# A change to a kernel

A Trainium2 kernel in raw Bass. Each change is traced through the code before it is run; then its result is given, and at the end why.

## The inputs

From the reference program:

~~~python
kernel_name = 'mk_macaron_d1_jaxref_r8_0481f6'
_drawn_inputs = setup_inputs
def setup_inputs(seed: int=0):
    np.random.seed(seed)
    _w = jnp.asarray
    def _L0_attn_setup():
        import jax, jax.numpy as jnp
        import numpy as np
        key = jax.random.key(seed)
        ks = jax.random.split(key, 6)
        B_, S, D, N = (8, 512, 128, 16)
        return {'x': jax.random.normal(ks[0], (B_, S, D), dtype=jnp.float32), 'A': jax.random.normal(ks[1], (N, N), dtype=jnp.float32), 'B': jax.random.normal(ks[2], (D, N), dtype=jnp.float32), 'C': jax.random.normal(ks[3], (N, D), dtype=jnp.float32), 'W_out': jax.random.normal(ks[4], (D, D), dtype=jnp.float32) * 0.02, 'b_out': jax.random.normal(ks[5], (D,), dtype=jnp.float32) * 0.02}
    _L0_attn_in = _L0_attn_setup()
    def _L0_ffn_setup():
        import jax, jax.numpy as jnp
        import numpy as np
        D_IN, D_HID = (128, 512)
        def _ternary(key, shape):
            return jax.random.randint(key, shape, -1, 2).astype(jnp.float32)
        def _tlin(x, w, s):
            return jnp.einsum('bsi,oi->bso', x, w) * s
        key = jax.random.key(seed)
        ks = jax.random.split(key, 12)
        inv = lambda fan: 1.0 / np.sqrt(fan).astype(np.float32)
        return {'x': jax.random.normal(ks[0], (4, 256, D_IN), dtype=jnp.float32), 'w1_w': _ternary(ks[1], (D_HID, D_IN)), 'w1_s': jax.random.uniform(ks[2], (D_HID,), dtype=jnp.float32) * inv(D_IN), 'w2_w': _ternary(ks[3], (D_HID, D_IN)), 'w2_s': jax.random.uniform(ks[4], (D_HID,), dtype=jnp.float32) * inv(D_IN), 'h1_w': _ternary(ks[5], (D_HID, D_HID)), 'h1_s': jax.random.uniform(ks[6], (D_HID,), dtype=jnp.float32) * inv(D_HID), 'h2_w': _ternary(ks[7], (D_HID, D_HID)), 'h2_s': jax.random.uniform(ks[8], (D_HID,), dtype=jnp.float32) * inv(D_HID), 'w3_w': _ternary(ks[9], (D_IN, D_HID)), 'w3_s': jax.random.uniform(ks[10], (D_IN,), dtype=jnp.float32) * inv(D_HID)}
    _L0_ffn_in = _L0_ffn_setup()
    _d = {'L0_attn_x': _L0_attn_in['x'], 'L0_attn_A': _L0_attn_in['A'], 'L0_attn_B': _L0_attn_in['B'], 'L0_attn_C': _L0_attn_in['C'], 'L0_attn_W_out': _L0_attn_in['W_out'], 'L0_attn_b_out': _L0_attn_in['b_out'], 'L0_ffn_w1_w': _L0_ffn_in['w1_w'], 'L0_ffn_w1_s': _L0_ffn_in['w1_s'], 'L0_ffn_w2_w': _L0_ffn_in['w2_w'], 'L0_ffn_w2_s': _L0_ffn_in['w2_s'], 'L0_ffn_h1_w': _L0_ffn_in['h1_w'], 'L0_ffn_h1_s': _L0_ffn_in['h1_s'], 'L0_ffn_h2_w': _L0_ffn_in['h2_w'], 'L0_ffn_h2_s': _L0_ffn_in['h2_s'], 'L0_ffn_w3_w': _L0_ffn_in['w3_w'], 'L0_ffn_w3_s': _L0_ffn_in['w3_s']}
    _x0 = _d['L0_attn_x']
    _d['L0_attn_x'] = jax.random.normal(jax.random.fold_in(jax.random.key(seed), 1), (8, 512, 128), dtype=_x0.dtype)
    del _x0
    return _d
def setup_inputs(seed=0):
    import zlib
    import numpy as np
    out = dict(_drawn_inputs(seed))
    spreads = {}
    factors = {}
    for name, (base, spread) in spreads.items():
        noise = np.random.default_rng([zlib.crc32(name.encode()), seed]).standard_normal(out[name].shape)
        drawn = base * np.exp(spread * noise) if base else spread * noise
        out[name] = jnp.asarray(drawn.astype(out[name].dtype))
    for name, factor in factors.items():
        out[name] = (out[name] * factor).astype(out[name].dtype)
    return out
~~~

## The kernel

This version passes the check below. Parts that the changes do not touch are left out, as marked.

~~~python
from contextlib import ExitStack
import concourse.bass as bass
from concourse import mybir
F32 = mybir.dt.float32
F32R = mybir.dt.float32r
I32 = mybir.dt.int32
ALU = mybir.AluOpType
ACT = mybir.ActivationFunctionType
P = 128
SEQS = 8
LENGTH = 512
STATES = 16
BLOCKS = 8
ROUNDS = BLOCKS - 1
STEPS = LENGTH // BLOCKS
CHUNKS = 8
CSTEPS = STEPS // CHUNKS
HCOLS = CSTEPS * BLOCKS
N = SEQS * HCOLS
FIRST = 3
FIRST_PASS = CHUNKS - FIRST
HID = 512
KT = HID // P
QT = N // P
EPS = 1e-5
def wait(engine, sem, value):
    if isinstance(value, int) and value <= 0:
        return
    engine.wait_ge(sem, value)
def build(nc, xT, xtok, w1T, w2T, h1T, h2T, w3T, scales, AT, Bm, CTrep, WoutT, ident_d, mask_d, outT):
    with ExitStack() as ctx:
        def sb(name, shape, dt=F32):
            return ctx.enter_context(nc.sbuf_tensor(name, shape, dt))
        def bank(name):
            return ctx.enter_context(nc.psum_tensor(name, [P, N], F32))
        def sem(name):
            return ctx.enter_context(nc.semaphore(name))
        WCOLS = [HID, HID, KT * HID, KT * HID, KT * P]
        WOFF = [sum(WCOLS[:i]) for i in range(6)]
        HALF = KT * HID // 2
        PIECES = [(0, HID), (HID, HID)] + [(WOFF[2] + i * HALF, HALF) for i in range(4)] + [(WOFF[4], KT * P)]
# ... lines 42 to 76 left out
        epsc = sb("epsc", [P, QT])
        xnt_f = sb("xnt_f", [P, N])
        xnt_m = sb("xnt_m", [P, N])
        xn_hi = sb("xn_hi", [P, N], F32R)
# ... lines 81 to 92 left out
        w_ne = y1[:, :, :].rearrange("p k n -> p (k n)")
        y23 = sb("y23", [P, KT, N])
        y1_hi = sb("y1_hi", [P, KT, N], F32R)
        y1_lo = sb("y1_lo", [P, KT, N], F32R)
        y2_hi = sb("y2_hi", [P, KT, N], F32R)
        y2_lo = sb("y2_lo", [P, KT, N], F32R)
        y3_hi = sb("y3_hi", [P, KT, N], F32R)
        y3_lo = sb("y3_lo", [P, KT, N], F32R)
        F = [bank(f"F{i}") for i in range(5)]
        FR = bank("FR")
        MI = bank("MI")
        SC = bank("SC")
        B2 = [F[0], F[1], F[2], F[3]]
        B1 = [(F[4], F[0]), (F[1], F[2]), (F[4], F[0]), (F[2], F[3])]
        B1_LATE = [(F[4], F[3]), (F[0], FR), (F[1], F[2]), (F[4], F[3])]
        B3 = [F[3], FR, F[4], F[0]]
        B4 = F[1]
        ld_w = [sem(f"ld_w{i}") for i in range(len(PIECES))]
# ... lines 111 to 138 left out
        th_r = sem("th_r")
        u_r = sem("u_r")
        y1_r = sem("y1_r")
        y1_hi_r = sem("y1_hi_r")
# ... lines 143 to 147 left out
        l3_mm = sem("l3_mm")
        y3_hi_r = sem("y3_hi_r")
        y3_lo_dve = sem("y3_lo_dve")
        y3_lo_pool = sem("y3_lo_pool")
        l4_mm = sem("l4_mm")
# ... lines 153 to 170 left out
        def g_from_x2(g):
            return isinstance(g, int) and g >= CHUNKS
        def wtile(w, layer, k, m):
            width = P if layer == 4 else HID
            off = WOFF[layer] + k * width + m * P
            return w[:, off:off + P]
        def cols(t, c, width=N):
            return t[:, bass.ds(c * width, width)]
        def slot(c):
            return (c - FIRST) % CHUNKS if isinstance(c, int) else c - FIRST
        @block.tensor
        def _(pe):
            def split_mm(out, layer, k, m, hi, lo, first, last, gen):
                pairs = [(w_hi, hi), (w_hi, lo)] + ([(w_lo, hi), (w_lo, lo)] if gen else [])
                for i, (w, y) in enumerate(pairs):
                    mm = nc.tensor.matmul(out, wtile(w, layer, k, m), y, start=first and i == 0,
                                          stop=last and i == len(pairs) - 1)
                return mm
            def middle_tokens(mid, att):
                pe.wait_ge(l4_out, mid + 1)
                wait(pe, xb_r, mid)
                wait(pe, x2_r, att)
                for q in range(QT):
                    mm = nc.tensor.transpose(MI[:, q * P:(q + 1) * P], x1c[:, q * P:(q + 1) * P], ident[:, :])
                mm.then_inc(tok["m"], 1)
            def front_tokens(g):
                pe.wait_ge(x2_r, g + 1 - CHUNKS)
                wait(pe, xn_lo_r, g)
                wait(pe, y1_r, 4 * g - 2)
                for q in range(QT):
                    mm = nc.tensor.transpose(FR[:, q * P:(q + 1) * P], lnin[:, q * P:(q + 1) * P], ident[:, :])
                mm.then_inc(tok["f"], 1)
            def to_features(kind, src, bankt, g):
                pe.wait_ge(normed[kind], g + 1)
                if kind == "f":
                    wait(pe, xn_lo_r, g)
                    wait(pe, y1_r, 4 * g - 2)
                for q in range(QT):
                    mm = nc.tensor.transpose(bankt[:, q * P:(q + 1) * P], src[:, q * P:(q + 1) * P], ident[:, :])
                mm.then_inc(feat[kind], 1)
            def layer1(g, m, gen, late=False):
                if m == 0:
                    pe.wait_ge(xn_lo_r, g + 1)
                if late:
                    if m == 0:
                        wait(pe, y3_hi_r, 4 * g)
                    if m == 2:
                        wait(pe, l4_out, g)
                elif m == 0:
                    wait(pe, y2_hi_r, 4 * g - 3)
                    wait(pe, y3_hi_r, 4 * g - 5)
                elif m == 1:
                    wait(pe, y2_hi_r, 4 * g - 1)
                if m == (3 if late else 2):
                    pe.wait_ge(y1_r, 4 * g + 1)
                if m == 3 and not late:
                    pe.wait_ge(y1_r, 4 * g + 2)
                    wait(pe, y3_hi_r, 4 * g - 3)
                banks = (B1_LATE if late else B1)[m]
                split_mm(banks[0][:, :], 0, 0, m, xn_hi[:, :], xn_lo[:, :], True, True, gen)
                split_mm(banks[1][:, :], 1, 0, m, xn_hi[:, :], xn_lo[:, :], True, True, gen).then_inc(l1_mm, 1)
            def layer2(g, m, gen, beside=lambda k: None):
                if m == 0:
                    wait(pe, y3_hi_r, 4 * g)
                    pe.wait_ge(y1_r, 4 * g + 3)
                if m == 1:
                    wait(pe, l4_out, g)
                for k in range(KT):
                    if m == 0:
                        pe.wait_ge(y1_hi_r, 4 * g + k + 1)
                        pe.wait_ge(y1_lo_r, 4 * g + k + 1)
                    mm = split_mm(B2[m][:, :], 2, k, m, y1_hi[:, k, :], y1_lo[:, k, :], k == 0, k == KT - 1, gen)
                    if k == KT - 1:
                        mm.then_inc(l2_mm, 1)
                    beside(k)
            def layer3(g, m, gen, overlap, beside=lambda k: None):
                if overlap and m >= 2:
                    pe.wait_ge(y1_r, 4 * g + 7)
                for k in range(KT):
                    if m == 0:
                        if k == 0:
                            pe.wait_ge(y2_hi_r, 4 * g + 4)
                        pe.wait_ge(y2_lo_pool if k % 2 == 0 else y2_lo_dve, 2 * g + k // 2 + 1)
                    mm = split_mm(B3[m][:, :], 3, k, m, y2_hi[:, k, :], y2_lo[:, k, :], k == 0, k == KT - 1, gen)
                    if k == KT - 1:
                        mm.then_inc(l3_mm, 1)
                    beside(k)
            def layer4(g, gen):
                for k in range(KT):
                    pe.wait_ge(y3_hi_r, 4 * g + k + 1)
                    if k == 0:
                        pe.wait_ge(y3_lo_pool, g + 1)
                    else:
                        pe.wait_ge(y3_lo_dve, (KT - 1) * g + k)
                    mm = split_mm(B4[:, :], 4, k, 0, y3_hi[:, k, :], y3_lo[:, k, :], k == 0, k == KT - 1, gen)
                mm.then_inc(l4_mm, 1)
            def x_times_b(c):
                pe.wait_ge(xn2_r, c + 1)
                mm = nc.tensor.matmul(MI[:, :], b_rep[:, :, :].rearrange("p b n -> p (b n)"), xn2[:, :],
                                      start=True, stop=True)
                mm.then_inc(xb_mm, 1)
            def scan_step(n, c, t, xb_chunks=None):
                s = n * CSTEPS + t
                if t == 0:
                    if xb_chunks is not None:
                        pe.wait_ge(xb_r, xb_chunks)
                    wait(pe, step_h, s)
                    nc.tensor.matmul(SC[:, 0:HCOLS], ident[:, :], cols(xb_all, c, HCOLS), start=True, stop=False,
                                     skip_group_check=True)
                wait(pe, step_h, s)
                off = c * HCOLS + t * BLOCKS
                nc.tensor.matmul(SC[:, t * BLOCKS:(t + 1) * BLOCKS], a_blk[:, :], h_all[:, bass.ds(off, BLOCKS)],
                                 start=False, stop=t == CSTEPS - 1, skip_group_check=True).then_inc(step_mm, 1)
            def attention(gb, c):
                pe.wait_ge(spread, gb + 1)
                wait(pe, x2_r, gb)
                mm = nc.tensor.matmul(MI[:, :], cw_rep[:, :], h_wide[:, :, :].rearrange("p b s -> p (b s)"),
                                      start=True, stop=True)
                mm.then_inc(att_mm, 1)
            def early_turn(g, gen, mid, scan, att=None):
                def step(t):
                    if scan is not None:
                        if t == 0 and att is not None:
                            wait(pe, ends_r, 1)
                            wait(pe, cw_ready, 1)
                        scan_step(scan[0], scan[1], t, mid + 1)
                def tokens(k):
                    if k == 1 and mid is not None:
                        middle_tokens(mid, 0 if att is None else att)
                if g_from_x2(g + 1):
                    front_tokens(g + 1)
                else:
                    to_features("f", xnt_f, FR, g + 1)
                layer2(g, 0, gen, tokens)
                layer2(g, 1, gen)
                layer2(g, 2, gen)
                if g_from_x2(g + 1):
                    to_features("f", xnt_f, FR, g + 1)
                    layer2(g, 3, gen, lambda k: to_features("m", xnt_m, MI, mid) if k == 1 else None)
                    layer1(g + 1, 0, gen)
                    x_times_b(mid)
                else:
                    if mid is not None:
                        to_features("m", xnt_m, MI, mid)
                    layer2(g, 3, gen)
                    if mid is not None:
                        if isinstance(mid, int) and mid == 0:
                            pe.wait_ge(pool_set, 2)
                            pe.wait_ge(ld_ab, 16 * SEQS)
                        x_times_b(mid)
                    layer1(g + 1, 0, gen)
                layer1(g + 1, 1, gen)
                step(0)
                layer3(g, 0, gen, True, beside=lambda k: step(1) if k == 1 else None)
                step(2)
                layer1(g + 1, 2, gen)
                step(3)
                layer3(g, 1, gen, True, beside=lambda k: step(4) if k == 1 else None)
                step(5)
                layer3(g, 2, gen, True, beside=lambda k: step(6) if k == 1 else None)
                step(7)
                layer3(g, 3, gen, True)
                layer1(g + 1, 3, gen)
                if att is not None:
                    attention(att, att)
                layer4(g, gen)
            def turn(g, gen, nxt, scan):
                def step(t):
                    if scan is not None:
                        scan_step(scan[0], scan[1], t)
                if nxt:
                    front_tokens(g + 1)
                layer2(g, 0, gen)
                step(0)
                layer2(g, 1, gen)
                step(1)
                layer2(g, 2, gen)
                step(2)
                if nxt:
                    to_features("f", xnt_f, FR, g + 1)
                layer2(g, 3, gen)
                step(3)
                if nxt:
                    layer1(g + 1, 0, gen)
                    layer1(g + 1, 1, gen)
                step(4)
                layer3(g, 0, gen, nxt)
                step(5)
                if nxt:
                    layer1(g + 1, 2, gen)
                layer3(g, 1, gen, nxt)
                step(6)
                layer3(g, 2, gen, nxt)
                step(7)
                layer3(g, 3, gen, nxt)
                if nxt:
                    layer1(g + 1, 3, gen)
                if scan is not None:
                    attention(scan[0] - FIRST_PASS, scan[1])
                layer4(g, gen)
            def program(gen):
                pe.wait_ge(w_hi_ready, len(PIECES))
                for m in range(2, KT):
                    layer1(0, m, gen, late=True)
                if gen:
                    pe.wait_ge(w_lo_ready, 1)
                early_turn(0, gen, None, None)
                early_turn(1, gen, 0, (0, FIRST))
                with pe.Fori(2, FIRST_PASS + 1) as k:
                    early_turn(k, gen, k - 1, (k - 1, k - 1 + FIRST))
                early_turn(CHUNKS - 2, gen, CHUNKS - 3, (FIRST_PASS, 0), 0)
                early_turn(CHUNKS - 1, gen, CHUNKS - 2, (FIRST_PASS + 1, 1), 1)
                def round_(r):
                    gb = r * CHUNKS
                    n = gb + FIRST_PASS
                    if isinstance(r, int):
                        early_turn(CHUNKS, gen, CHUNKS - 1, (FIRST_PASS + 2, 2), 2)
                    else:
                        pe.wait_ge(ends_r, r + 1)
                        for t in range(CSTEPS):
                            scan_step(n, 0, t)
                        attention(gb, 0)
                        front_tokens(gb + CHUNKS)
                        for t in range(CSTEPS):
                            scan_step(n + 1, 1, t)
                        to_features("f", xnt_f, FR, gb + CHUNKS)
                        attention(gb + 1, 1)
                        for m in range(KT):
                            layer1(gb + CHUNKS, m, gen, late=True)
                        turn(gb + CHUNKS, gen, True, (n + 2, 2))
                    with pe.Fori(1, CHUNKS - 2) as k:
                        turn(gb + k + CHUNKS, gen, True, (n + k + 2, k + 2))
                    turn(gb + 2 * CHUNKS - 2, gen, True, None)
                    if isinstance(r, int):
                        pe.wait_ge(h_nes_r, 1)
                        nc.tensor.matmul(MI[0:1, 0:1], h_nes[:, :], ones[:, :], start=True, stop=True).then_inc(agree_mm, 1)
# ... lines 407 to 415 left out
            nc.tensor.matmul(MI[:, 0:P], ct[:, :], wout[:, :], start=True, stop=True).then_inc(cw_mm, 1)
            to_features("f", xnt_f, FR, 0)
            pe.wait_ge(w_hi_ready, 2)
            pe.wait_ge(w_lo1_ready, 1)
# ... lines 420 to 431 left out
        def _(dve):
            def statistics(kind, g, tile, st, mv):
                for q in range(QT):
                    i = nc.vector.bn_stats(st[:, q, :], tile[:, q * P:(q + 1) * P])
                i.then_inc(bns[kind], 1)
                dve.wait_ge(bns[kind], g + 1)
                nc.vector.memset(spare[:, :], 0.0)
                for q in range(QT):
                    i = nc.vector.bn_aggr(mv[:, q, :], st[:, q, :])
                i.then_inc(var[kind], 1)
            def first_stats(g):
                if isinstance(g, int) and g == 0:
                    dve.wait_ge(ld_x0, 16)
                else:
                    dve.wait_ge(ld_x, 16)
                statistics("f", g, cols(xt_all, g), st_f, mv_f)
            def front_stats(g):
                dve.wait_ge(tok["f"], g + 1 - CHUNKS)
                statistics("f", g, FR, st_f, mv_f)
            def middle_stats(mid):
                dve.wait_ge(tok["m"], mid + 1)
                statistics("m", mid, MI, st_m, mv_m)
            def normalise(kind, g, bankt, mv, rs, out):
                dve.wait_ge(rstd[kind], g + 1)
                wait(dve, feat[kind], g)
                for q in range(QT):
                    i = nc.vector.tensor_scalar(out[:, q * P:(q + 1) * P], bankt[:, q * P:(q + 1) * P],
                                                mv[:, q, 0:1], rs[:, q:q + 1], ALU.subtract, ALU.mult)
                i.then_inc(normed[kind], 1)
            def xn_low(g):
                dve.wait_ge(xn_hi_r, g + 1)
                nc.vector.tensor_tensor(xn_lo[:, :], FR[:, :], xn_hi[:, :].bitcast(F32), ALU.subtract).then_inc(xn_lo_r, 1)
            def layer1(g, m, late=False):
                banks = (B1_LATE if late else B1)[m]
                dve.wait_ge(th_r, 4 * g + m + 1)
                wait(dve, y1_r, 4 * g + m - 1)
                nc.vector.scalar_tensor_tensor(out=u[:, m % 2, :], in0=th[:, m % 2, :], scalar=1.0, in1=banks[0][:, :],
                                               op0=ALU.add, op1=ALU.mult).then_inc(u_r, 1)
                dve.wait_ge(u_r, 4 * g + m + 1)
                wait(dve, y1_lo_r, 4 * g - 3 + m)
                nc.vector.scalar_tensor_tensor(out=y1[:, m, :], in0=banks[1][:, :], scalar=s12h[:, m:m + 1],
                                               in1=u[:, m % 2, :], op0=ALU.mult, op1=ALU.mult).then_inc(y1_r, 1)
                if late:
                    return
                dve.wait_ge(y1_r, 4 * g + m + 1)
                wait(dve, l2_mm, 4 * g)
                nc.vector.tensor_copy(y1_hi[:, m, :], y1[:, m, :]).then_inc(y1_hi_r, 1)
            def low(g, k, hi_r, y, y_hi, y_lo, out_sem):
                dve.wait_ge(hi_r, 4 * g + k + 1)
                nc.vector.tensor_tensor(y_lo[:, k, :], y[:, k, :], y_hi[:, k, :].bitcast(F32), ALU.subtract).then_inc(out_sem, 1)
            def layer4(phase, g, c):
                dve.wait_ge(l4_mm, g + 1)
                if phase == 0:
                    dve.wait_ge(ld_xall, 16)
                    wait(dve, x1_saved, 16 * g)
                    wait(dve, tok["m"], g)
                    res, dst = cols(x_all, c), x1c[:, :]
                else:
                    gb = g - CHUNKS
                    dve.wait_ge(x2_saved, 16 * (gb + 1))
                    wait(dve, out_sem, 16 * gb)
                    res, dst = cols(x2_all, c), outb[:, :]
                nc.vector.scalar_tensor_tensor(out=dst, in0=B4[:, :], scalar=s3h[:, :], in1=res,
                                               op0=ALU.mult, op1=ALU.add).then_inc(l4_out, 1)
            def spread_states(gb, c):
                dve.wait_ge(step_h, (gb + FIRST_PASS + 1) * CSTEPS)
                wait(dve, att_mm, gb)
                states = h_all[:, bass.ds(c * HCOLS + BLOCKS, HCOLS)]
                nc.vector.tensor_tensor(h_wide[:, :, :], states.unsqueeze(1).broadcast_to([P, SEQS, HCOLS]),
                                        mask[:, :].unsqueeze(2).broadcast_to([P, SEQS, HCOLS]), ALU.mult).then_inc(spread, 1)
            def attention(gb, c):
                dve.wait_ge(att_mm, gb + 1)
                wait(dve, x2_saved, 16 * gb)
                wait(dve, tok["f"], gb)
                dve.wait_ge(x1_saved, 16 * min(slot(c) + 1, CHUNKS) if isinstance(c, int) else 16 * CHUNKS)
                nc.vector.scalar_tensor_tensor(out=lnin[:, :], in0=MI[:, :], scalar=sc[:, 4 * KT + 1:4 * KT + 2],
                                               in1=cols(x_all, slot(c)), op0=ALU.add, op1=ALU.add).then_inc(x2_r, 1)
            def own_xb(c):
                dve.wait_ge(xb_mm, c + 1)
                wait(dve, xb_r, c)
                nc.vector.tensor_tensor(xb_own[:, :, :], MI[:, :].rearrange("p (b s) -> p b s", b=SEQS),
                                        mask[:, :].unsqueeze(2).broadcast_to([P, SEQS, HCOLS]), ALU.mult).then_inc(xb_own_r, 1)
                dve.wait_ge(xb_own_r, c + 1)
                place = (c + FIRST) % CHUNKS if isinstance(c, int) else c + FIRST
                nc.vector.reduce_sum(cols(xb_all, place, HCOLS), xb_own[:, :, :].rearrange("p b s -> p s b"),
                                     axis=mybir.AxisListType.X).then_inc(xb_r, 1)
            def restart(r):
                dve.wait_ge(step_h, (r * CHUNKS + FIRST_PASS) * CSTEPS)
                nc.vector.tensor_copy(h_all[:, 1:BLOCKS], h_all[:, STEPS * BLOCKS:STEPS * BLOCKS + BLOCKS - 1]).then_inc(ends_r, 1)
            def early_turn(phase, k, g, mid, att=None):
                x2 = g_from_x2(g + 1)
                if x2:
                    front_stats(g + 1)
                else:
                    xn_low(g + 1)
                if mid is not None:
                    middle_stats(mid)
                ahead = not isinstance(g, int) or g + 2 < CHUNKS
                if ahead:
                    first_stats(g + 2)
                if att == 0:
                    restart(0)
                if x2:
                    normalise("f", g + 1, FR, mv_f, rs_f, xnt_f)
                if mid is not None:
                    normalise("m", mid, MI, mv_m, rs_m, xnt_m)
                if x2:
                    xn_low(g + 1)
                if ahead:
                    normalise("f", g + 2, cols(xt_all, g + 2), mv_f, rs_f, xnt_f)
                low(g, 1, y2_hi_r, y23, y2_hi, y2_lo, y2_lo_dve)
                if mid is not None:
                    own_xb(mid)
                low(g, 3, y2_hi_r, y23, y2_hi, y2_lo, y2_lo_dve)
                for m in range(KT - 1):
                    layer1(g + 1, m)
                low(g, 1, y3_hi_r, y23, y3_hi, y3_lo, y3_lo_dve)
                if att is not None:
                    spread_states(att, att)
                low(g, 2, y3_hi_r, y23, y3_hi, y3_lo, y3_lo_dve)
                low(g, 3, y3_hi_r, y23, y3_hi, y3_lo, y3_lo_dve)
                if att is not None:
                    attention(att, att)
                layer1(g + 1, KT - 1)
                layer4(phase, g, k)
            def turn(k, g, nxt, att):
                if nxt:
                    front_stats(g + 1)
                    normalise("f", g + 1, FR, mv_f, rs_f, xnt_f)
                low(g, 1, y2_hi_r, y23, y2_hi, y2_lo, y2_lo_dve)
                if nxt:
                    xn_low(g + 1)
                low(g, 3, y2_hi_r, y23, y2_hi, y2_lo, y2_lo_dve)
                if nxt:
                    for m in range(KT - 1):
                        layer1(g + 1, m)
                low(g, 1, y3_hi_r, y23, y3_hi, y3_lo, y3_lo_dve)
                low(g, 2, y3_hi_r, y23, y3_hi, y3_lo, y3_lo_dve)
                if att is not None:
                    spread_states(att[0], att[1])
                low(g, 3, y3_hi_r, y23, y3_hi, y3_lo, y3_lo_dve)
                if att is not None:
                    attention(att[0], att[1])
                if nxt:
                    layer1(g + 1, KT - 1)
                layer4(1, g, k)
            def count(i):
                off, width = PIECES[i]
                dve.wait_ge(w_hi_ready, i + 1)
                wait(dve, ne_ready, i - 1)
                nc.vector.scalar_tensor_tensor(out=w_ne[:, (i % 2) * HALF:(i % 2) * HALF + width],
                                               in0=w_raw[:, off:off + width], scalar=0.0,
                                               in1=w_hi[:, off:off + width].bitcast(F32), op0=ALU.add,
                                               op1=ALU.not_equal, accum_out=ne_cnt[:, i:i + 1]).then_inc(ne_ready, 1)
            nc.vector.memset(h_all[:, 0:BLOCKS], 0.0)
            nc.vector.memset(h_all[:, FIRST * HCOLS:FIRST * HCOLS + BLOCKS], 0.0)
            nc.vector.memset(ones[:, :], 1.0)
            nc.vector.memset(epsc[:, :], EPS)
            nc.vector.memset(mhalf[:, :], -0.5).then_inc(set_up, 1)
            first_stats(0)
            count(0)
            normalise("f", 0, cols(xt_all, 0), mv_f, rs_f, xnt_f)
            count(1)
            dve.wait_ge(ld_sc, 16)
            nc.vector.tensor_scalar(s1h[:, :], sc[:, 0:KT], 0.5, None, ALU.mult).then_inc(set_up, 1)
            nc.vector.tensor_scalar(s3h[:, :], sc[:, 4 * KT:4 * KT + 1], 0.5, None, ALU.mult).then_inc(set_up, 1)
            dve.wait_ge(set_up, 3)
            nc.vector.tensor_tensor(s12h[:, :], s1h[:, :], sc[:, KT:2 * KT], ALU.mult).then_inc(set_up, 1)
            dve.wait_ge(set_up, 4)
            count(2)
            xn_low(0)
            first_stats(1)
            normalise("f", 1, cols(xt_all, 1), mv_f, rs_f, xnt_f)
            for i in range(3, len(PIECES)):
                count(i)
            dve.wait_ge(ne_ready, len(PIECES))
            nc.vector.reduce_sum(ne_sum[:, :], ne_cnt[:, :], axis=mybir.AxisListType.X).then_inc(ne_ready, 1)
            dve.wait_ge(gen_mm, 1)
            nc.vector.tensor_scalar(general[:, :], SC[0:1, 0:1], 0.0, None, ALU.is_gt).then_inc(gen_ready, 1)
            for m in range(KT):
                layer1(0, m, late=True)
# ... lines 613 to 618 left out
            def round_(r):
                gb = r * CHUNKS
                if isinstance(r, int):
                    early_turn(1, 0, CHUNKS, CHUNKS - 1, 2)
                else:
                    restart(r)
                    spread_states(gb, 0)
                    attention(gb, 0)
                    front_stats(gb + CHUNKS)
                    normalise("f", gb + CHUNKS, FR, mv_f, rs_f, xnt_f)
                    xn_low(gb + CHUNKS)
                    spread_states(gb + 1, 1)
# ... lines 631 to 634 left out
                with dve.Fori(1, CHUNKS - 2) as k:
                    turn(k, gb + k + CHUNKS, True, (gb + k + 2, k + 2))
                if isinstance(r, int):
                    dve.wait_ge(step_h, (FIRST_PASS + CHUNKS) * CSTEPS)
                    nc.vector.tensor_tensor(h_ne[:, 1:BLOCKS], h_all[:, 1:BLOCKS],
# ... lines 640 to 643 left out
                turn(CHUNKS - 2, gb + 2 * CHUNKS - 2, True, None)
                if isinstance(r, int):
                    dve.wait_ge(agree_mm, 1)
                    nc.vector.tensor_scalar(again[:, :], MI[0:1, 0:1], 0.0, None, ALU.is_gt).then_inc(again_r, 1)
# ... lines 648 to 655 left out
        def _(act):
            def front(g):
                act.wait_ge(feat["f"], g + 1)
                wait(act, l1_mm, 4 * g)
                nc.scalar.copy(xn_hi[:, :], FR[:, :]).then_inc(xn_hi_r, 1)
            def layer1(g, m, banks=B1):
                act.wait_ge(l1_mm, 4 * g + m + 1)
                wait(act, u_r, 4 * g + m - 1)
                nc.scalar.activation(th[:, m % 2, :], banks[m][0][:, :], ACT.Tanh, scale=s1h[:, m:m + 1]).then_inc(th_r, 1)
            def y1_high(g, m):
                act.wait_ge(y1_r, 4 * g + m + 1)
                wait(act, l2_mm, 4 * g)
                nc.scalar.copy(y1_hi[:, m, :], y1[:, m, :]).then_inc(y1_hi_r, 1)
            def layer1_late(g, beside=lambda m: None):
                for m in range(KT):
                    layer1(g, m, B1_LATE)
                    beside(m)
                    if m:
                        y1_high(g, m - 1)
                y1_high(g, KT - 1)
            def gelu(g, m, mm, bankt, s, y_hi, y_read, next_mm, hi_r):
                act.wait_ge(mm, 4 * g + m + 1)
                wait(act, *y_read)
                nc.scalar.activation(y23[:, m, :], bankt[:, :], ACT.Gelu, scale=s)
                wait(act, *next_mm)
                nc.scalar.activation(y_hi[:, m, :], bankt[:, :], ACT.Gelu, scale=s).then_inc(hi_r, 1)
            def gelu2(g, m):
                gelu(g, m, l2_mm, B2[m], sc[:, 2 * KT + m:2 * KT + m + 1], y2_hi,
                     (y3_lo_pool, g) if m == 0 else (y3_lo_dve, (KT - 1) * (g - 1) + m), (l3_mm, 4 * g), y2_hi_r)
            def gelu3(g, m):
                gelu(g, m, l3_mm, B3[m], sc[:, 3 * KT + m:3 * KT + m + 1], y3_hi,
                     (y2_lo_pool if m % 2 == 0 else y2_lo_dve, 2 * g + m // 2 + 1), (l4_mm, g), y3_hi_r)
            def middle_copy(c):
                act.wait_ge(feat["m"], c + 1)
                nc.scalar.copy(xn2[:, :], MI[:, :]).then_inc(xn2_r, 1)
            def scan_step(n, c, t):
                act.wait_ge(step_mm, n * CSTEPS + t + 1)
                nc.scalar.activation(h_all[:, bass.ds(c * HCOLS + (t + 1) * BLOCKS, BLOCKS)],
                                     SC[:, t * BLOCKS:(t + 1) * BLOCKS], ACT.Tanh).then_inc(step_h, 1)
            def early_turn(g, mid, scan):
                x2 = g_from_x2(g + 1)
                def step(t):
                    if scan is not None:
                        scan_step(scan[0], scan[1], t)
                if not x2:
                    front(g + 1)
                gelu2(g, 0)
                gelu2(g, 1)
                if x2:
                    front(g + 1)
                gelu2(g, 2)
                if mid is not None:
                    middle_copy(mid)
                gelu2(g, 3)
                layer1(g + 1, 0)
                layer1(g + 1, 1)
                step(0)
                step(1)
                step(2)
                gelu3(g, 0)
                step(3)
                layer1(g + 1, 2)
                step(4)
                step(5)
                gelu3(g, 1)
                step(6)
                step(7)
                gelu3(g, 2)
                gelu3(g, 3)
                layer1(g + 1, 3)
            def turn(g, nxt, scan):
                def step(t):
                    if scan is not None:
                        scan_step(scan[0], scan[1], t)
                gelu2(g, 0)
                step(0)
                gelu2(g, 1)
                step(1)
                gelu2(g, 2)
                step(2)
                if nxt:
                    front(g + 1)
                gelu2(g, 3)
                step(3)
                if nxt:
                    layer1(g + 1, 0)
                    layer1(g + 1, 1)
                step(4)
                gelu3(g, 0)
                step(5)
                if nxt:
                    layer1(g + 1, 2)
                gelu3(g, 1)
                step(6)
                gelu3(g, 2)
                step(7)
                gelu3(g, 3)
                if nxt:
                    layer1(g + 1, 3)
            def hi_part(i):
                off, width = PIECES[i]
                act.wait_ge(ld_w[i], 16)
                nc.scalar.copy(w_hi[:, off:off + width], w_raw[:, off:off + width]).then_inc(w_hi_ready, 1)
            for i in range(2):
                hi_part(i)
            act.wait_ge(cw_mm, 1)
            nc.scalar.copy(cw_rep[:, :], MI[:, 0:P]).then_inc(cw_ready, 1)
            hi_part(2)
            front(0)
            for i in range(3, len(PIECES)):
                hi_part(i)
            act.wait_ge(ld_sc, 16)
            act.wait_ge(set_up, 4)
            layer1_late(0)
            early_turn(0, None, None)
            early_turn(1, 0, (0, FIRST))
            with act.Fori(2, FIRST_PASS + 1) as k:
                early_turn(k, k - 1, (k - 1, k - 1 + FIRST))
            early_turn(CHUNKS - 2, CHUNKS - 3, (FIRST_PASS, 0))
            early_turn(CHUNKS - 1, CHUNKS - 2, (FIRST_PASS + 1, 1))
            def round_(r):
                gb = r * CHUNKS
                n = gb + FIRST_PASS
                if isinstance(r, int):
                    early_turn(CHUNKS, CHUNKS - 1, (FIRST_PASS + 2, 2))
                else:
                    for t in range(CSTEPS):
                        scan_step(n, 0, t)
                    for t in range(CSTEPS):
                        scan_step(n + 1, 1, t)
                    front(gb + CHUNKS)
                    layer1_late(gb + CHUNKS)
                    turn(gb + CHUNKS, True, (n + 2, 2))
                with act.Fori(1, CHUNKS - 2) as k:
                    turn(gb + k + CHUNKS, True, (n + k + 2, k + 2))
# ... lines 791 to 799 left out
        def _(pool):
            def inverse_std(kind, g, mv, ve, rs):
                pool.wait_ge(var[kind], g + 1)
                pool.tensor_tensor(ve[:, :], mv[:, :, 1], epsc[:, :], ALU.add).then_inc(veps[kind], 1)
                pool.wait_ge(veps[kind], g + 1)
                wait(pool, normed[kind], g)
                pool.tensor_tensor(rs[:, :], ve[:, :], mhalf[:, :], ALU.pow).then_inc(rstd[kind], 1)
            def low(g, k, hi_r, per, y, y_hi, y_lo, out_sem, free):
                pool.wait_ge(hi_r, 4 * g + k + 1)
                wait(pool, *free)
                pool.tensor_tensor(y_lo[:, k, :], y[:, k, :], y_hi[:, k, :].bitcast(F32), ALU.subtract).then_inc(out_sem, 1)
            def layer1(g, ms=range(KT)):
                for m in ms:
                    low(g, m, y1_hi_r, 4, y1, y1_hi, y1_lo, y1_lo_r, (l2_mm, 4 * g))
            def early_turn(g, mid):
                x2 = g_from_x2(g + 1)
                if x2:
                    inverse_std("f", g + 1, mv_f, ve_f, rs_f)
                if mid is not None:
                    inverse_std("m", mid, mv_m, ve_m, rs_m)
                if not isinstance(g, int) or g + 2 < CHUNKS:
                    inverse_std("f", g + 2, mv_f, ve_f, rs_f)
                rest(g, True)
            def turn(g, nxt):
                if nxt:
                    inverse_std("f", g + 1, mv_f, ve_f, rs_f)
                rest(g, nxt)
            def rest(g, nxt):
                low(g, 0, y2_hi_r, 2, y23, y2_hi, y2_lo, y2_lo_pool, (l3_mm, 4 * g))
                low(g, 2, y2_hi_r, 2, y23, y2_hi, y2_lo, y2_lo_pool, (l3_mm, 4 * g))
                if nxt:
                    layer1(g + 1, range(1))
                low(g, 0, y3_hi_r, 2, y23, y3_hi, y3_lo, y3_lo_pool, (l4_mm, g))
                if nxt:
                    layer1(g + 1, range(1, KT))
            pool.memset(a_blk[:, :], 0.0).then_inc(pool_set, 1)
# ... lines 836 to 859 left out
            def round_(r):
                gb = r * CHUNKS
                if isinstance(r, int):
                    early_turn(CHUNKS, CHUNKS - 1)
                else:
                    inverse_std("f", gb + CHUNKS, mv_f, ve_f, rs_f)
                    layer1(gb + CHUNKS)
                    turn(gb + CHUNKS, True)
                with pool.Fori(1, CHUNKS - 2) as k:
                    turn(gb + k + CHUNKS, True)
                turn(gb + 2 * CHUNKS - 2, True)
                turn(gb + 2 * CHUNKS - 1, False)
# ... lines 872 to 878 left out
        def _(sp):
# ... lines 880 to 898 left out
            def save_x1(k):
                sp.wait_ge(l4_out, k + 1)
                sp.dma_start(cols(x_all, k), x1c[:, :]).then_inc(x1_saved, 16)
            with sp.Fori(0, CHUNKS - 2) as k:
                save_x1(k)
            def round_(r):
                gb = r * CHUNKS
                for c in range(2):
                    sp.wait_ge(x2_r, gb + c + 1)
                    sp.dma_start(cols(x2_all, c), lnin[:, :]).then_inc(x2_saved, 16)
                    if isinstance(r, int):
                        save_x1(CHUNKS - 2 + c)
                with sp.Fori(0, CHUNKS - 2) as k:
# ... lines 912 to 927 left out
def kernel(**inputs):
# ... lines 929 to 932 left out
    v = {k[3:]: np.asarray(a) for k, a in inputs.items()}
    tiles = lambda w: np.ascontiguousarray(w.T.reshape(-1, P, w.shape[0]).transpose(1, 0, 2)).reshape(P, -1)
    col = lambda s: s.reshape(-1, P).T
    x = np.roll(v["attn_x"].reshape(SEQS, BLOCKS, CHUNKS, CSTEPS, P), -FIRST, axis=2).transpose(2, 0, 3, 1, 4)
    arrays = {
# ... lines 938 to 945 left out
        "CTrep": np.ascontiguousarray(np.tile(v["attn_C"].T, (1, SEQS))),
# ... lines 947 to 951 left out
    args = [nc.dram_tensor(f"in_{n}", a.shape, _mybir.dt.from_np(a.dtype), kind="ExternalInput").ap()
            for n, a in arrays.items()]
    out = nc.dram_tensor("out", (P, CHUNKS * N), F32, kind="ExternalOutput").ap()
# ... lines 955 to 959 left out
~~~

## The check

Each version is built for the chip and then run in the instruction-level simulator with its race detector on. The run must end, and the outputs must be finite and agree with the reference within bounds. A version can fail by a data race, a semaphore race, a deadlock, NaN or inf, wrong values, a read of memory that it has not written, or a refusal by the build. The simulator fills memory that was never written with NaN and refuses most reads of bytes that still belong to an earlier tile.

## Change 1, to the kernel above

~~~diff
--- before.py
+++ after.py
@@ -244,7 +244,9 @@
                         mm.then_inc(l2_mm, 1)
                     beside(k)
             def layer3(g, m, gen, overlap, beside=lambda k: None):
-                if overlap and m >= 2:
+                if overlap and m == 2:
+                    pe.wait_ge(u_r, 4 * g + 7)
+                if overlap and m == 3:
                     pe.wait_ge(y1_r, 4 * g + 7)
                 for k in range(KT):
                     if m == 0:
@@ -294,14 +296,13 @@
                             wait(pe, ends_r, 1)
                             wait(pe, cw_ready, 1)
                         scan_step(scan[0], scan[1], t, mid + 1)
-                def tokens(k):
-                    if k == 1 and mid is not None:
-                        middle_tokens(mid, 0 if att is None else att)
                 if g_from_x2(g + 1):
                     front_tokens(g + 1)
-                else:
+                elif isinstance(g, int) and g == 0:
                     to_features("f", xnt_f, FR, g + 1)
-                layer2(g, 0, gen, tokens)
+                layer2(g, 0, gen)
+                if mid is not None:
+                    middle_tokens(mid, 0 if att is None else att)
                 layer2(g, 1, gen)
                 layer2(g, 2, gen)
                 if g_from_x2(g + 1):
@@ -324,13 +325,15 @@
                 layer3(g, 0, gen, True, beside=lambda k: step(1) if k == 1 else None)
                 step(2)
                 layer1(g + 1, 2, gen)
-                step(3)
-                layer3(g, 1, gen, True, beside=lambda k: step(4) if k == 1 else None)
-                step(5)
-                layer3(g, 2, gen, True, beside=lambda k: step(6) if k == 1 else None)
+                layer3(g, 1, gen, True, beside=lambda k: step(3) if k == 0 else None)
+                step(4)
+                layer3(g, 2, gen, True, beside=lambda k: step(5) if k == 1 else None)
+                step(6)
+                layer1(g + 1, 3, gen)
                 step(7)
                 layer3(g, 3, gen, True)
-                layer1(g + 1, 3, gen)
+                if not isinstance(g, int) or g + 2 < CHUNKS:
+                    to_features("f", xnt_f, FR, g + 2)
                 if att is not None:
                     attention(att, att)
                 layer4(g, gen)
@@ -361,10 +364,10 @@
                 layer3(g, 1, gen, nxt)
                 step(6)
                 layer3(g, 2, gen, nxt)
+                if nxt:
+                    layer1(g + 1, 3, gen)
                 step(7)
                 layer3(g, 3, gen, nxt)
-                if nxt:
-                    layer1(g + 1, 3, gen)
                 if scan is not None:
                     attention(scan[0] - FIRST_PASS, scan[1])
                 layer4(g, gen)
@@ -546,13 +549,13 @@
                 for m in range(KT - 1):
                     layer1(g + 1, m)
                 low(g, 1, y3_hi_r, y23, y3_hi, y3_lo, y3_lo_dve)
+                low(g, 2, y3_hi_r, y23, y3_hi, y3_lo, y3_lo_dve)
+                layer1(g + 1, KT - 1)
                 if att is not None:
                     spread_states(att, att)
-                low(g, 2, y3_hi_r, y23, y3_hi, y3_lo, y3_lo_dve)
                 low(g, 3, y3_hi_r, y23, y3_hi, y3_lo, y3_lo_dve)
                 if att is not None:
                     attention(att, att)
-                layer1(g + 1, KT - 1)
                 layer4(phase, g, k)
             def turn(k, g, nxt, att):
                 if nxt:
@@ -567,13 +570,13 @@
                         layer1(g + 1, m)
                 low(g, 1, y3_hi_r, y23, y3_hi, y3_lo, y3_lo_dve)
                 low(g, 2, y3_hi_r, y23, y3_hi, y3_lo, y3_lo_dve)
+                if nxt:
+                    layer1(g + 1, KT - 1)
                 if att is not None:
                     spread_states(att[0], att[1])
                 low(g, 3, y3_hi_r, y23, y3_hi, y3_lo, y3_lo_dve)
                 if att is not None:
                     attention(att[0], att[1])
-                if nxt:
-                    layer1(g + 1, KT - 1)
                 layer4(1, g, k)
             def count(i):
                 off, width = PIECES[i]
@@ -697,7 +700,7 @@
                 def step(t):
                     if scan is not None:
                         scan_step(scan[0], scan[1], t)
-                if not x2:
+                if isinstance(g, int) and g == 0:
                     front(g + 1)
                 gelu2(g, 0)
                 gelu2(g, 1)
@@ -712,17 +715,19 @@
                 step(0)
                 step(1)
                 step(2)
+                layer1(g + 1, 2)
                 gelu3(g, 0)
                 step(3)
-                layer1(g + 1, 2)
                 step(4)
+                gelu3(g, 1)
                 step(5)
-                gelu3(g, 1)
                 step(6)
+                gelu3(g, 2)
+                layer1(g + 1, 3)
                 step(7)
-                gelu3(g, 2)
+                if not isinstance(g, int) or g + 2 < CHUNKS:
+                    front(g + 2)
                 gelu3(g, 3)
-                layer1(g + 1, 3)
             def turn(g, nxt, scan):
                 def step(t):
                     if scan is not None:
@@ -741,17 +746,17 @@
                     layer1(g + 1, 0)
                     layer1(g + 1, 1)
                 step(4)
+                step(5)
+                if nxt:
+                    layer1(g + 1, 2)
                 gelu3(g, 0)
-                step(5)
-                if nxt:
-                    layer1(g + 1, 2)
                 gelu3(g, 1)
                 step(6)
                 gelu3(g, 2)
+                if nxt:
+                    layer1(g + 1, 3)
                 step(7)
                 gelu3(g, 3)
-                if nxt:
-                    layer1(g + 1, 3)
             def hi_part(i):
                 off, width = PIECES[i]
                 act.wait_ge(ld_w[i], 16)
~~~

### Trace

1. The hunks in diff order, without judgement.
 - PE `layer3`: m=2 (bank F4) waits `u_r` 4g+7 in place of `y1_r`; m=3 (F0) keeps `y1_r` 4g+7.
 - PE `early_turn`, top: `middle_tokens` (MI) moves from inside `layer2(g, 0)` to after it, and `to_features("f", xnt_f, FR, g + 1)` stays only for g=0.
 - PE `early_turn`, tail: scan steps (SC, `step_h`) move, `layer1(g + 1, 3)` (F2, F3) moves before `step(7)`, and a new `to_features("f", xnt_f, FR, g + 2)` follows `layer3(g, 3)`.
 - PE `turn`: `layer1(g + 1, 3)` moves before `step(7)`.
 - DVE, both turns: `layer1(g + 1, KT - 1)` moves up, after the `low(g, 2, y3_hi_r...)`.
 - ACT `early_turn`: the `front(g + 1)` at the top only at g=0, `front(g + 2)` before `gelu3(g, 3)`, and layer1 2 and 3 move earlier.
 - ACT `turn`: layer1 2 and 3 move earlier.

2. F4 under the weaker wait: is it free when `layer3(g, 2)` writes it? `B1[2]` is `(F4, F0)`. `th` on ACT reads F4, then the DVE `u` operation reads it behind `th_r`. That operation increments `u_r` to 4(g+1)+2+1 = 4g+7. The y1 operation reads only `banks[1]`, which is F0, and `layer3(g, 3)` still waits `y1_r` 4g+7 for F0. Both readers of F4 are behind the new wait.

3. `layer1(g + 1, 3)` writes F2 and F3 earlier. Its waits come to `y1_r` 4g+6 (m=1 has left F2) and `y3_hi_r` 4(g+1)-3 = 4g+1 (`gelu3(g, 0)` has read F3 twice). For g=0 these are 6 and 1. The bank users are covered, but only the first gelu3 of the turn is proved done.

4. Can the reordered queues block each other?
 - PE now runs layer3 0, step 2, layer1 2, layer3 1 with step 3 at k=0, step 4, layer3 2 with step 5, step 6, layer1 3, step 7, layer3 3.
 - ACT runs steps 0 to 2, layer1 2, gelu3 0, steps 3 and 4, gelu3 1, steps 5 and 6, gelu3 2, layer1 3, step 7, front, gelu3 3.
 - Each ACT entry needs a PE entry whose own waits name earlier ACT entries: layer1 3 needs `y3_hi_r` 4g+1 from gelu3 0, and step 7 needs `step_h` from step 6.
 - DVE `low(g, 2)` needs gelu3 2, then its layer1 3 needs th 3; `y1_lo_r` there is 4(g+1)-3+3 = 4g+4, from the previous group. `spread_states` waits for step 7, which ACT issues before gelu3 3.
 - In `turn`, PE emits step 5 and then layer1 2, matching ACT.
 No cycle appears.

5. Feature counts for the shifted transpose. Turn 0 does `to_features` 1 and then 2, turn 1 does 3, and the Fori with k=2..5 does 4..7. Turns 6 and 7 do none of this kind, and turn 7 uses `front_tokens(8)`. ACT `front` runs 1, 2, then 3, 4..7, in the same order. For group g+2 `normed["f"]` must reach g+3: DVE's `normalise("f", g + 2...)` waits `feat` g+2, supplied by the previous turn, so it runs in turn g. `front(g + 2)` waits `l1_mm` 4g+8, which `layer1(g + 1, 3)` reaches, so `xn_hi` is no longer being read. The counts agree.

6. The moved `middle_tokens`: it still waits `l4_out` mid+1 and `xb_r` mid, and `tok["m"]` still comes before PE's `to_features("m", ...)`. DVE `middle_stats` simply waits longer. No bank other than MI is involved, and the middle transposes stay before `x_times_b`.

7. Who else uses FR when the new `to_features("f", xnt_f, FR, g + 2)` writes it? `B3[1]` is FR, so `layer3(g, 1)` fills FR and ACT's `gelu3(g, 1)` reads it twice, into `y23` and then `y3_hi`, announcing the end by `y3_hi_r` 4g+2. Formerly the next write of FR came after `layer4(g)`, whose `pe.wait_ge(y3_hi_r, 4 * g + k + 1)` reached 4g+4. The new place is before `layer4(g, gen)`. Its own waits are `normed` g+3, `xn_lo_r` g+2 and `y1_r` 4(g+2)-2 = 4g+6. None is raised by gelu3 1. Does something earlier on PE order it?

8. Middle trip, k=3, with scan present: `step(7)` stands before `layer3(g, 3)` and waits `step_h` n*8+7, so ACT's step 6 must be done. ACT issues step 6 after `gelu3(g, 1)`, and the PSUM page of the Trainium skill calls ScalarE's queue strict FIFO. The order therefore passes through the scan. The same holds for g=1, where scan is `(0, FIRST)`. The last trip k=5 is alike.

9. First trip: `early_turn(0, gen, None, None)` has scan None, so `step(7)` emits nothing. The new condition `g + 2 < CHUNKS` is 2 < 8, so the transposes into FR are emitted. PE's waits after `layer3(0, 1)` are:
 - `u_r` 7 in `layer3(0, 2)`;
 - `y1_r` 5 or 6 and `y3_hi_r` 1 in `layer1(1, 3)`;
 - `y1_r` 7 in `layer3(0, 3)`;
 - `normed["f"]` 3, `xn_lo_r` 2 and `y1_r` 6 in `to_features`.
 Could `y1_r` 7 imply gelu3 1? It depends on `th_r` 7 from ACT's `layer1(1, 2)`, which now stands before `gelu3(0, 0)`. DVE's `layer1(1, 2)` also precedes `low(0, 1, y3_hi_r...)`. `normed` 3 and `xn_lo_r` 2 come from earlier parts of DVE's turn. `y3_hi_r` 1 proves gelu3 0 only.

10. So for g=0 nothing makes the PE transposes into FR wait for ACT's reads in `gelu3(0, 1)`, whose second read may additionally stand behind other waits. PE runs `layer3(0, 2)`, `layer1(1, 3)` and `layer3(0, 3)` in between, which gives time but no order. The PSUM page warns that a TensorE write and a ScalarE read of one bank in the same quadrants collide, without arbitration.

11. The remaining place: ACT's `front(2)` follows gelu3 1 on the same queue, so its reading of FR adds no constraint on PE before the write. Elided lines of `program` cannot insert a wait inside these printed functions, and the call for turn 0 is printed.

12. Weighing: the bank hand-overs of F4, F0, F2 and F3 close, and the queues show no cycle. The fault met first is the FR overwrite in turn 0, where the missing scan removes the only chain that orders it in later turns. On typical timing the values might still be right, but a detector that follows semaphores should report unordered accesses. The forecast is a data race on FR.

Verdict before the run: it fails with a data race (chance of passing: 8 in 100).

### Result

The version failed with a data race.

~~~text
PsumBankConflict: PSUM bank conflict (core 0): PE WRITE(FR) and the earlier Activation READ(FR) both use PSUM bank 5, partitions 0-31, and nothing orders them: the earlier instruction is Activation instruction #33 and engine PE is only synchronized with Activation instructions through #31.
Prior Instruction I-7841 : ACT Activation out=[dt.float32r@y3_hi_set+512:[[2048, 128], [1, 512]]] in=[dt.float32@FR_set:[[512, 128], [1, 512]], 0, dt.float32@sc_set+13:[[18, 128], [1, 1]], 0] func=ActivationFunctionType.Gelu  update:S[y3_hi_r]++1
Current Instruction I-216 :  PE Matmult wait:S[y1_r]>=6 out=[dt.float32@FR_set:[[512, 128], [1, 128]]] in=[dt.float32@ident_set:[[128, 128], [1, 128]], dt.float32@xnt_f_set:[[512, 128], [1, 128]]] start_tensor_calc=True stop_tensor_calc=True is_transpose=True tile_size=(128, 128) tile_position=(0, 0) 
~~~

## Trying a fix

Steps 9 and 10 found it: PE's `y1_r` 6 is group 2's transpose into FR, and #33, at `y3_hi` offset 512, is the second Gelu of `gelu3(0, 1)`. PE's proof ends at #31. The new transpose must itself wait `y3_hi_r` 4g+2, independently of a scan.

~~~diff
--- before.py
+++ after.py
@@ -334,4 +334,5 @@
                 layer3(g, 3, gen, True)
                 if not isinstance(g, int) or g + 2 < CHUNKS:
+                    pe.wait_ge(y3_hi_r, 4 * g + 2)
                     to_features("f", xnt_f, FR, g + 2)
                 if att is not None:
~~~

The count 4g+2 is raised by the second Gelu of `gelu3(g, 1)`, so both reads of FR precede the transposes; at g=0 it is 2. ACT issues that Gelu before `front(g + 2)`, and its matmuls precede the wait on PE, so no cycle arises. In scan turns the wait adds nothing new. The moved writes of F2 and F3, and F4 under the weaker wait, have their own waits. A hidden fault in the left-out lines remains the main risk. Chance of passing: 88 in 100.

The patched version passed the check.

The run confirms that the added order ends the race and exposes no second fault or deadlock; the version was not run on a chip. It cures the fault: PE now waits for ACT's second read of FR before overwriting it. Only turn 0 gains an order. The moved hunks passed together, and none was tested alone.

## Why change 1 failed

The deciding rule is that a PE write and an ACT read of one bank and quadrant need an order. Before the change `layer4`'s wait for `y3_hi_r` 4g+4 stood ahead of the next write of FR, with or without a scan.

The PSUM page of the Trainium skill says the chip does not arbitrate, raises `PSUM_COLLISION` and returns wrong data, so an overlap would spoil the result on a chip; the intervening matmuls may hide it (not run).

The trace in hindsight. Steps 7 to 9 decided it: FR's two users, the scan chain in later turns, and its absence in turn 0.

False points:
- Step 5, "supplied by the previous turn": at g=0 the needed `feat` 2 comes from `to_features` 1 in turn 0 itself.
- Step 9, "`y1_r` 5 or 6" in `layer1(1, 3)`: 4*1+2 is 6 only; 5 belongs to `layer1(1, 2)`, before `layer3(0, 1)`.
- Step 10, the second read "may additionally stand behind other waits": at g=0 `(l4_mm, g)` is 0 and `wait` returns at once.

None of these alters the finding. The patched version, which differs only by the added wait, supports the closings of steps 2 to 6. DVE's call for turn 0 is not among the printed lines, so step 9 takes DVE's order from the printed functions; the message, with PE's proof ending at #31, agrees with it.

To carry over. When a PSUM write moves ahead of a block that held its waits, recount what the remaining waits prove about the bank's last reader, and do it for every trip, including one where an optional scan that orders the other trips is absent, as in turn 0 here.
